# A change to a kernel

A Trainium2 kernel in raw Bass. Each change is traced through the code before it is run; then its result is given, and at the end why.

## The inputs

From the reference program:

~~~python
kernel_name = 'mk_perceiver_d2_seqx_r4_59ca26'
~~~

The reference program's inputs, by name, type and shape:

~~~text
x: float32 [4, 256, 256]
ctx_1024: float32 [4, 4096, 256]
mask_BxSxS2_ik1: int32 [4, 256, 4096]
L0_xattn_Wq: float32 [1024, 256]
L0_xattn_bq: float32 [1024]
L0_xattn_Wk: float32 [1024, 256]
L0_xattn_bk: float32 [1024]
L0_xattn_Wv: float32 [1024, 256]
L0_xattn_bv: float32 [1024]
L0_xattn_Wo: float32 [256, 1024]
L0_xattn_bo: float32 [256]
L0_attn_in_w: float32 [1024, 256]
L0_attn_conv_w: float32 [512, 1, 4]
L0_attn_conv_b: float32 [512]
L0_attn_xproj_w: float32 [48, 512]
L0_attn_dt_w: float32 [512, 16]
L0_attn_dt_b: float32 [512]
L0_attn_A_log: float32 [512, 16]
L0_attn_D: float32 [512]
L0_attn_out_w: float32 [256, 512]
L0_ffn_norm_gamma: float32 [256]
L0_ffn_slot_norm_gamma: float32 [256]
L0_ffn_slot_embeds: float32 [8, 128, 256]
L0_ffn_w1: float32 [8, 256, 1024]
L0_ffn_b1: float32 [8, 1024]
L0_ffn_w2: float32 [8, 1024, 256]
L0_ffn_b2: float32 [8, 256]
L1_xattn_Wq: float32 [256, 256]
L1_xattn_bq: float32 [256]
L1_xattn_Wk: float32 [256, 256]
L1_xattn_bk: float32 [256]
L1_xattn_Wv: float32 [256, 256]
L1_xattn_bv: float32 [256]
L1_xattn_Wo: float32 [256, 256]
L1_xattn_bo: float32 [256]
L1_attn_Wq: float32 [256, 256]
L1_attn_bq: float32 [256]
L1_attn_Wk: float32 [256, 256]
L1_attn_bk: float32 [256]
L1_attn_Wv: float32 [256, 256]
L1_attn_bv: float32 [256]
L1_attn_Wo: float32 [256, 256]
L1_attn_bo: float32 [256]
L1_ffn_w_gate: float32 [768, 256]
L1_ffn_w_up: float32 [768, 256]
L1_ffn_w_down: float32 [256, 768]
~~~

## The kernel

This version passes the check below. Parts that the changes do not touch are left out, as marked.

~~~python
from collections import namedtuple
from contextlib import ExitStack
import concourse.bass as bass
from concourse import mybir
F32 = mybir.dt.float32
F32R = mybir.dt.float32r
BF16 = mybir.dt.bfloat16
I32 = mybir.dt.int32
ALU = mybir.AluOpType
ACT = mybir.ActivationFunctionType
AX = mybir.AxisListType
P = 128
BANK = 512
B = 4
S = 256
D = 256
S2 = 4096
KD = D // P
QT = S // P
# ... lines 20 to 36 left out
        return (scope or self.ctx).enter_context(self.nc.sbuf_tensor(name, shape, dt, side=side))
# ... lines 38 to 47 left out
def setup(k):
    k.X = k.sb("x_residual", [P, NT, D])
    k.PS = k.ctx.enter_context(k.nc.psum_tensor("psum", [P, 8, BANK], F32))
# ... lines 51 to 55 left out
    k.Y = k.sb("y_normed", [P, NT, D])
    k.YT = k.sb("y_transposed", [P, KD, TOK])
# ... lines 58 to 64 left out
    k.sp.dma_start(k.X[:], k.dram["x"].rearrange("b (q p) d -> p (b q) d", p=P)).then_inc(k.io.x_in, 16)
# ... lines 66 to 73 left out
    for engine in (k.pe, k.act, k.dve, k.pool):
        engine.wait_ge(k.io.constants, 1)
def first_stats_dve(k):
    k.dve.wait_ge(k.io.x_in, 16)
    for t in range(NT):
        k.dve.bn_stats(k.stats[:, t, :], k.X[:, t, :]).then_inc(k.ln.stats, 1)
def norm_dve(k, l):
# ... lines 81 to 87 left out
    for t in range(NT):
        k.dve.tensor_scalar(k.Y[:, t, :], k.X[:, t, :], k.mv[:, t, 0:1], k.rstd[:, t:t + 1],
                            ALU.subtract, ALU.mult).then_inc(k.ln.y, 1)
# ... lines 91 to 102 left out
def yt_dve(k, n):
    for g in range(NT // 4):
        k.dve.wait_ge(k.ln.yt_pe, 4 * n + KD * g + 1)
        k.dve.tensor_copy(k.YT[:, 0, 4 * g * P:4 * (g + 1) * P], k.PS[:, KD * g, :]).then_inc(k.ln.yt_dve, 1)
def yt_act(k, n):
    for g in range(NT // 4):
        k.act.wait_ge(k.ln.yt_pe, 4 * n + KD * g + 2)
        k.act.copy(k.YT[:, 1, 4 * g * P:4 * (g + 1) * P], k.PS[:, KD * g + 1, :]).then_inc(k.ln.yt_act, 1)
# ... lines 111 to 144 left out
    t["peaks"], t["sums"] = sb("chunk_peaks", [P, 2, CH]), sb("piece_sums", [P, 2, XW_PIECES])
# ... lines 146 to 153 left out
def wide_sp(k, t, s, ctxT_in, ctxN_in):
    sp, d = k.sp, k.dram
    def load_words(b, c):
        sp.dma_start(t["raw"](b, c), d["ctxT"][b].rearrange("(k p) s -> p k s", p=P)[
            :, :, c * BANK:(c + 1) * BANK]).then_inc(ctxT_in[c], 16)
# ... lines 159 to 204 left out
def wide_pe(k, t, s, ctxT_in, ctxN_in):
    pe, PS, HK = k.pe, k.PS, XW_HK
# ... lines 207 to 221 left out
    def turn(i, c):
# ... lines 223 to 226 left out
        for j in range(JC):
            at = c * BANK + j * P
# ... lines 229 to 311 left out
def wide_act(k, t, s, ctxT_in, ctxN_in):
    act, PS, d = k.act, k.PS, k.dram
    def et_copy(i, c):
# ... lines 315 to 317 left out
        act.copy(t["ET"][:, 0, :, :], PS[:, 3, :].rearrange("p (j q) -> p j q", j=JC)).then_inc(s.et_act, 1)
    def exponentials(i, piece):
        if piece == 0:
            act.wait_ge(s.neg, i + 1)
            if i >= 2:
                act.wait_ge(s.rinv, i - 1)
        part = t["E"][:, i % 2, piece * S2 // XW_PIECES:(piece + 1) * S2 // XW_PIECES]
        act.activation(part, part, ACT.Exp, bias=t["neg"][:, i:i + 1],
                       accum_out=t["sums"][:, i % 2, piece:piece + 1]).then_inc(s.exp, 1)
# ... lines 327 to 366 left out
def wide_dve(k, t, s, ctxT_in, ctxN_in):
    dve, PS, HK = k.dve, k.PS, XW_HK
# ... lines 369 to 374 left out
    def scores(i):
        dve.wait_ge(s.filled, i + 1)
        dve.wait_ge(s.mask, 16 * (i + 1))
        for c in range(CH):
# ... lines 379 to 382 left out
            dve.tensor_reduce(t["peaks"][:, i % 2, c:c + 1], t["E"][:, i % 2, cols], AX.X, ALU.max).then_inc(s.peak, 1)
    def row_peak(i):
        dve.wait_ge(s.peak, CH * (i + 1))
        dve.tensor_reduce(t["neg"][:, i:i + 1], t["peaks"][:, i % 2, :], AX.X, ALU.max, negate=True).then_inc(s.neg, 1)
    def reciprocal_sum(i):
        dve.wait_ge(s.exp, XW_PIECES * (i + 1))
        dve.tensor_reduce(t["total"][:, i:i + 1], t["sums"][:, i % 2, :], AX.X, ALU.add).then_inc(s.total, 1)
# ... lines 390 to 401 left out
    def added(i):
        dve.wait_ge(s.o_pe, i + 1)
        dve.wait_ge(s.plus, i + 1)
        dve.tensor_tensor(k.X[:, i, :], k.X[:, i, :], PS[:, 7, 0:D], ALU.add).then_inc(s.x, 1)
        dve.wait_ge(s.x, i + 1)
        dve.bn_stats(k.stats[:, i, :], k.X[:, i, :]).then_inc(k.ln.stats, 1)
# ... lines 408 to 431 left out
    dve.tensor_reduce(t["dot"][:], t["biases"][:], AX.X, ALU.add).then_inc(s.bias_dot, 1)
# ... lines 433 to 440 left out
    for half in range(TOK // BANK):
        cols = slice(half * BANK, (half + 1) * BANK)
        for c in range(KD):
# ... lines 444 to 447 left out
            dve.tensor_tensor(t["qT"][:, 1, c, cols], t["q_raw"][:, c, :], t["qT"][:, 0, c, cols].bitcast(F32),
                              ALU.subtract).then_inc(s.q_lo, 1)
    dve.wait_ge(s.small_pe, 1)
    dve.tensor_scalar(t["small"][:], PS[:, 5, 0:NT], t["beta"][:, 0:1], -XW_SCALE, ALU.add, ALU.mult).then_inc(s.small, 1)
    dve.wait_ge(s.small, 1)
    dve.tensor_scalar(t["fill"][:], t["small"][:], XW_MASKED, None, ALU.add).then_inc(s.small, 1)
    for i in range(NT):
# ... lines 455 to 463 left out
        dve.tensor_tensor(t["rowC"][:], PS[:, 5, 0:D], t["bo"][:], ALU.add).then_inc(s.row, 1)
# ... lines 465 to 467 left out
def wide_pool(k, t, s, ctxT_in, ctxN_in):
    def split_low(b, c):
        k.pool.wait_ge(s.ctx_hi, CH * b + c + 1)
        k.pool.tensor_tensor(t["ctxT"][:, c, 1, :, :], t["raw"](b, c), t["ctxT"][:, c, 0, :, :].bitcast(F32),
                             ALU.subtract).then_inc(s.ctx_lo, 1)
# ... lines 473 to 475 left out
    for i in range(NT):
        k.pool.tensor_tensor(k.X[:, i, :], k.X[:, i, :], t["rowC"][:], ALU.add).then_inc(s.plus, 1)
# ... lines 478 to 484 left out
        for engine in (wide_sp, wide_act, wide_pe, wide_dve, wide_pool):
# ... lines 486 to 512 left out
        self.step, self.at = step, 0
# ... lines 514 to 517 left out
def context_sp(k, t, sems):
# ... lines 519 to 523 left out
    def fetch(i):
        for a in range(2):
            sp.dma_start(t["loaded"][:, i % 2, a, :, :], k.ctx_words[i // CH, a].rearrange("(k p) s -> p k s", p=P)[
                :, :, i % CH * BANK:(i % CH + 1) * BANK]).then_inc((s.in0, s.in1)[i % 2], 16)
# ... lines 528 to 546 left out
def context_pool(k, t, sems):
# ... lines 548 to 551 left out
    for n, (w, w2) in enumerate(((t["wk"], t["wk2"]), (t["wv"], t["wv2"]))):
        pool.tensor_copy(w2[:, 0, :, :], w).then_inc(s.words, 1)
        pool.wait_ge(s.words, 2 * n + 2)
        pool.tensor_tensor(w2[:, 1, :, :], w, w2[:, 0, :, :].bitcast(F32), ALU.subtract).then_inc(s.words, 1)
def context_pe(k, t, sems, bank, free):
    s, kp, kr, ks = sems
    pe, PS = k.pe, k.PS
# ... lines 559 to 569 left out
    def values(i, pair):
        free("values", i, pair)
        for j in range(2):
            at = (2 * pair + j) * P
# ... lines 574 to 672 left out
def mixer_numbers():
    at = 0
# ... lines 675 to 688 left out
    MX_USE.update((use, r) for r, use in enumerate(MX_ORDER))
# ... lines 690 to 727 left out
    for at in (0, MX_COPY):
# ... lines 729 to 760 left out
    pe, PS, DT = k.pe, k.PS, MX_DT
# ... lines 762 to 852 left out
def mixer_act(k, t, s, ct, cs):
    act, PS, DT, d = k.act, k.PS, MX_DT, k.dram
# ... lines 855 to 863 left out
    def gates(m):
        for half in range(2):
            act.wait_ge(s.inproj, 2 * m + half + 1)
            act.activation(t["gate"][m - DT][:, half * BANK:(half + 1) * BANK], PS[:, mx_bank(2 * m + half), :],
                           ACT.Silu).then_inc(s.gate, 1)
    def copies(m):
        for half in range(2):
# ... lines 871 to 873 left out
            act.copy(t["xpad"][:, m % 2, 2 * half:2 * half + 2, MX_PAD:],
# ... lines 875 to 903 left out
    def spread(half, q, first):
        for j in range(first, first + MX_NQ):
# ... lines 906 to 909 left out
            act.copy(t["Cb" if of_c else "Bb"][:, n, :], PS[:, mx_bank_of("spread", r), :]).then_inc(s.spread, 1)
# ... lines 911 to 939 left out
def mixer_dve(k, t, s, ct, cs):
    dve, PS, DT = k.dve, k.PS, MX_DT
    norm_dve(k, 1)
    yt_dve(k, 1)
    dve.tensor_tensor(t["pick"][:], k.ident[:, 0:MX_COPY], k.ident[:, MX_COPY:], ALU.add).then_inc(s.word_lo, 1)
# ... lines 945 to 947 left out
    for m in range(DT):
        u = t["U"][:, m, :].rearrange("p (b s) -> p b s", b=B)
        dve.wait_ge(s.xc, 2 * m + 2)
        dve.tensor_scalar(u, t["xpad"][:, m % 2, :, 0:S], t["conv_w"][:, m, 0:1], t["conv_b"][:, m:m + 1],
                          ALU.mult, ALU.add).then_inc(s.tap, 1)
        for j in range(1, MX_TAPS):
            dve.wait_ge(s.tap, MX_TAPS * m + j)
            dve.scalar_tensor_tensor(u, t["xpad"][:, m % 2, :, j:j + S], t["conv_w"][:, m, j:j + 1], u,
                                     ALU.mult, ALU.add).then_inc(s.tap, 1)
    def words(half):
        cols = slice(half * BANK, (half + 1) * BANK)
# ... lines 959 to 962 left out
        dve.tensor_tensor(t["xwords"][MX_COPY:, cols], PS[MX_COPY:, MX_Y, :], t["xwords"][MX_COPY:, cols].bitcast(F32),
                          ALU.subtract).then_inc(s.word_lo, 1)
# ... lines 965 to 977 left out
    def recur(i):
# ... lines 979 to 981 left out
        dve.tensor_tensor_scan(flat, t["decay"][i % MX_DECAYS].rearrange("p n t -> p (n t)"), flat, 0.0,
                               ALU.mult, ALU.add).then_inc(s.scan, 1)
# ... lines 984 to 990 left out
    def added(i):
        h = t["state"][:, i % MX_STATES, :, :]
        dve.wait_ge(s.cmul, i + 1)
        dve.tensor_tensor(h[:, 0, :], h[:, 0, :], h[:, 1, :], ALU.add).then_inc(s.cadd, 1)
    def gated(i):
# ... lines 996 to 1000 left out
        dve.scalar_tensor_tensor(t["U"][:, m, tokens], t["U"][:, m, tokens], t["skip"][:, m:m + 1],
                                 PS[:, MX_Y, :], ALU.mult, ALU.add).then_inc(s.y, 1)
# ... lines 1003 to 1017 left out
    for tile in range(NT):
        dve.wait_ge(s.out, tile + 1)
        dve.tensor_tensor(k.X[:, tile, :], k.X[:, tile, :], PS[:, tile % 2, 0:D], ALU.add).then_inc(s.x, 1)
        dve.wait_ge(s.x, tile + 1)
        dve.bn_stats(k.stats[:, tile, :], k.X[:, tile, :]).then_inc(k.ln.stats, 1)
# ... lines 1023 to 1027 left out
        for engine in (mixer_sp, mixer_pool, mixer_act, mixer_pe, mixer_dve):
# ... lines 1029 to 1095 left out
def moe_pool(k, t, s):
    k.pool.memset(t["EO"][:, :, :, D:], 1.0)
    for e in range(ME_E):
        k.pool.wait_ge(s.w1h, e + 1)
        k.pool.tensor_tensor(t["w1"][:, 1, :, :], t["w1_raw"][:], t["w1"][:, 0, :, :].bitcast(F32),
                             ALU.subtract).then_inc(s.w1l, 1)
        k.pool.wait_ge(s.w2h, e + 1)
        k.pool.tensor_tensor(t["w2"][:, 1, :, :], t["w2_raw"][:], t["w2"][:, 0, :, :].bitcast(F32),
                             ALU.subtract).then_inc(s.w2l, 1)
def moe_pe(k, t, s):
    pe, PS = k.pe, k.PS
# ... lines 1107 to 1115 left out
    def logits(e):
        if e:
            pe.wait_ge(s.lexp, 2 * e)
        for half in range(2):
            for kd in range(KD):
                last = pe.matmul(PS[:, half, :], t["slotsT"][:, kd, e * P:(e + 1) * P],
                                 k.YT[:, kd, half * BANK:(half + 1) * BANK], start=(kd == 0), stop=(kd == KD - 1))
        last.then_inc(s.lpe, 1)
    def turn(n, sources):
        if n >= 2:
            pe.wait_ge(s.tcopy, n - 1)
        for j, src in enumerate(sources):
# ... lines 1128 to 1144 left out
    def slot_inputs(e):
        pe.wait_ge(s.tcopy, me_turn(e) + 2)
        for c in range(KD):
# ... lines 1148 to 1150 left out
            for b in range(B):
                for q in range(QT):
                    last = pe.matmul(PS[:, 6 + use % 2, b * P:(b + 1) * P], k.Y[:, b * QT + q, c * P:(c + 1) * P],
# ... lines 1154 to 1176 left out
    transposed(k.Y, NT, 4)
# ... lines 1178 to 1200 left out
def moe_act(k, t, s):
    act, PS, d = k.act, k.PS, k.dram
    def logits():
        return PS[:, 0:2, :].rearrange("p a n -> p (a n)")
    def split_w1(e):
# ... lines 1206 to 1208 left out
        act.copy(t["w1"][:, 0, :, :], t["w1_raw"][:]).then_inc(s.w1h, 1)
    def split_w2(e):
# ... lines 1211 to 1213 left out
        act.copy(t["w2"][:, 0, :, :], t["w2_raw"][:]).then_inc(s.w2h, 1)
# ... lines 1215 to 1223 left out
    def raw_logits(e):
        act.copy(t["mixT"][:, e, :], logits()).then_inc(s.lexp, 1)
# ... lines 1226 to 1233 left out
    for kind, tiles in enumerate((t["slots"], k.Y)):
# ... lines 1235 to 1243 left out
    for kind, dst in enumerate((t["slotsT"], k.YT)):
        for g in range(NT // 4):
            act.wait_ge(s.st_pe, 4 * kind + KD * g + 2)
            act.copy(dst[:, 1, 4 * g * P:4 * (g + 1) * P], PS[:, 4 * kind + KD * g + 1, :]).then_inc(s.st_act, 1)
# ... lines 1248 to 1267 left out
def moe_dve(k, t, s):
    dve, PS = k.dve, k.PS
    def logits():
        return PS[:, 0:2, :].rearrange("p a n -> p (a n)")
    def fill_weights(e):
        dve.wait_ge(s.lpe, e + 1)
        dve.tensor_reduce(t["fill_neg"][:, e, :], logits().rearrange("p (b s) -> p b s", b=B), AX.X, ALU.max,
# ... lines 1275 to 1287 left out
    def token_peaks():
        for g in range(NT // 4):
            n = me_turn(ME_E) + g
            dve.wait_ge(s.tpe, n + 1)
            dve.tensor_reduce(t["mix_neg"][:, 4 * g:4 * g + 4], PS[:, 4 + n % 2, :].rearrange("p (j q) -> p j q", j=4), AX.X,
                              ALU.max, negate=True).then_inc(s.tcopy, 1)
    def shifted(e):
        if e == 0:
            dve.wait_ge(s.lpe, ME_E + 1)
        dve.tensor_tensor(t["mixT"][:, e, :], t["mixT"][:, e, :], logits(), ALU.add).then_inc(s.mix, 1)
# ... lines 1298 to 1305 left out
    def slot_inputs(e):
        if e:
            dve.wait_ge(s.hpe, ME_HM * e)
        for c in range(KD):
# ... lines 1310 to 1313 left out
            dve.tensor_tensor(t["slot_in"][:, 1, c, :], PS[:, 6 + use % 2, :], t["slot_in"][:, 0, c, :].bitcast(F32),
                              ALU.subtract).then_inc(s.go, 1)
    def hidden(e):
        if e:
            dve.wait_ge(s.gpe, me_out(e - 1, B - 1) + 1)
        for m in range(ME_HM):
# ... lines 1320 to 1323 left out
            dve.tensor_tensor(t["H"][:, 1, m, :], t["H_raw"][:, m % 2, :], t["H"][:, 0, m, :].bitcast(F32),
                              ALU.subtract).then_inc(s.hlo, 1)
            if e == ME_LAST and m % 2:
                shifted(m // 2)
    def output(e, b):
# ... lines 1329 to 1331 left out
        dve.tensor_tensor(t["EO"][:, e, b, 0:D], PS[:, 6 + use % 2, 0:D], t["b2"][:], ALU.add).then_inc(s.go, 1)
# ... lines 1333 to 1341 left out
    for kind, (tiles, weight) in enumerate(((t["slots"], t["slot_gamma"]), (k.Y, t["gamma"]))):
# ... lines 1343 to 1345 left out
    for kind, dst in enumerate((t["slotsT"], k.YT)):
# ... lines 1347 to 1384 left out
XN_PAIRS = XN_HEADS // 2 * XN_GROUPS
XN_W = 32
XN_KT = S2 // P
XN_STEPS = XN_KT // 2
XN_VW = XN_DH + 1
# ... lines 1390 to 1398 left out
XN_N = B * XN_PAIRS
XN_TOP = CH * QT
XN_LEAD = 6
# ... lines 1402 to 1409 left out
def narrow_before(n, step):
# ... lines 1411 to 1419 left out
    if step == 14 and n + 1 < XN_N:
# ... lines 1421 to 1425 left out
def narrow_numbers():
    uses = list(XN_FIRST)
    for n in range(XN_N):
        for step in range(XN_STEPS):
            uses += narrow_before(n, step) + [("exp", n, step, a) for a in range(2)]
    XN_USE.update((use, r) for r, use in enumerate(uses))
narrow_numbers()
# ... lines 1433 to 1438 stand in the diff
    return XN_PAIRS - (b == B - 1)
def narrow_parts(b):
    return (0, P), (1, P if b < B - 1 else XN_END)
def narrow_rows(a, first=0, last=XN_ROWS):
    return slice(a * XN_HALF + first, a * XN_HALF + last)
def narrow_load_keys(k, there, tile, n, half):
# ... lines 1445 to 1447 left out
    for a in range(2):
        head = slice((2 * pair + a) * XN_DH, (2 * pair + a + 1) * XN_DH)
        for at, word in XN_KEY_ROWS:
            k.sp.dma_start(tile[narrow_rows(a, at, at + XN_DH), cols], k.K_words[word, b, head, cols]).then_inc(there, 16)
# ... lines 1452 to 1458 left out
def narrow_tiles(k, scope):
    def sb(name, shape, dt=F32):
        return k.sb("xn_" + name, shape, dt, scope)
    t = {"wq": sb("wq", [P, KD, D]), "bq": sb("bq", [P, KD]), "wo": sb("wo", [P, KD, D]),
         "bo": sb("bo", [P, D]), "bv": sb("bv", [P, KD]), "bvB": sb("bv_all_columns", [P, KD, P]),
         "row": sb("row_constant", [P, D]), "qx": k.Y[:, 0:KD, :], "qw": sb("q_words", [P, 2, KD, S], F32R),
         "Q": sb("q_stack", [P, 2, XN_PAIRS, S], F32R),
         "K": [k.xn_keys] + [sb(f"k_words{i}", [P, S2]) for i in range(1, XN_KSLOTS)], "V": sb("v", [P, 2, XN_KT * 2 * XN_VW + XN_VPAD]),
# ... lines 1467 to 1472 stand in the diff
    t["OT"] = late[:, 20 * S:22 * S].rearrange("p (c s) -> p c s", c=KD)
    t["sums"] = late[:, XN_LATE + FFN_W_SIZE:XN_LATE + FFN_W_SIZE + 2 * S].rearrange("p (i s) -> p i s", i=2)
    t["proj"] = late[:, 22 * S:24 * S].rearrange("p (q d) -> p q d", q=QT)
    return t
# ... lines 1477 to 1483 stand in the diff
    sp, d = k.sp, k.dram
    vs = k.ctx_sems[0].vs
    Rd = k.nc.dram_tensor("rsum_rows", (B, D // XN_DH, S), F32, kind="Internal").ap()
    Qd = k.nc.dram_tensor("q_rows", (2, B, D, S), F32, kind="Internal").ap()
    def load_keys(n, half):
        narrow_load_keys(k, keys[n % XN_KSLOTS][half], t["K"][n % XN_KSLOTS], n, half)
# ... lines 1490 to 1497 left out
    def load_queries(b):
        sp.wait_ge(s.q_out, 32 * (b + 1))
        if b >= 2:
            sp.wait_ge(s.made, XN_USE["exp", XN_PAIRS * (b - 1) - 1, XN_STEPS - 1, 1] + 1)
        for at, word in XN_QUERY_ROWS:
            for a in range(2):
                sp.dma_start(t["Q"][narrow_rows(a, at, at + XN_DH), b % 2, :, :].bitcast(F32),
# ... lines 1505 to 1509 left out
    def head_rows(n):
# ... lines 1511 to 1517 left out
        for a in range(2):
            head = 2 * pair + a
            c, first = head * XN_DH // P, head * XN_DH % P
            for half in range(2):
                at = XN_W * (2 * half + a)
                sp.dma_start(t["O"][first:first + XN_DH, c, half, :], t["sums"][at:at + XN_DH, n % 2, :]
                             ).then_inc(s.o_in, 16)
                sp.dma_start(t["den"][head * XN_SPREAD:(head + 1) * XN_SPREAD, half, :],
                             t["sums"][at + XN_DH:at + XN_VW, n % 2, :].rearrange("o (e s) -> o e s", e=XN_SPREAD)
# ... lines 1527 to 1562 left out
    for n in range(XN_N):
        if n < XN_N - 1:
            head_rows(n)
        if n + 2 < XN_N:
            sp.wait_ge(s.sum, XN_STEPS * (n + 1))
# ... lines 1568 to 1572 left out
        if n + XN_KSLOTS < XN_N:
            sp.wait_ge(s.made, XN_USE["exp", n, XN_STEPS - 1, 1] + 1)
# ... lines 1575 to 1578 left out
def narrow_pool(k, t, sems):
    s = sems[0]
    pool = k.pool
    def query(b):
# ... lines 1583 to 1585 left out
        pool.tensor_tensor(t["qw"][:, 1, :, :], t["qx"][:], t["qw"][:, 0, :, :].bitcast(F32), ALU.subtract
                           ).then_inc(s.qlo, 1)
    def zeros(b):
        if b >= 2:
            pool.wait_ge(s.made, XN_USE["exp", XN_PAIRS * (b - 1) - 1, XN_STEPS - 1, 1] + 1)
        for a in range(2):
            rows = narrow_rows(a, XN_SHIFT, XN_LOW)
# ... lines 1593 to 1598 stand in the diff
            pool.wait_ge(s.made, XN_USE["shift", m - 1] + 1)
        neg = t["neg"][:, m % 2, :].rearrange("p (q a) -> p q a", a=2)
        pool.tensor_copy(t["neg_words"][:, :, :, XN_SHIFT], neg).then_inc(s.words, 1)
        pool.wait_ge(s.words, 2 * m + 1)
        pool.tensor_tensor(t["neg_words"][:, :, :, XN_SHIFT + 1], neg, t["neg_words"][:, :, :, XN_SHIFT].bitcast(F32),
                           ALU.subtract).then_inc(s.words, 1)
    def halves(b):
# ... lines 1606 to 1608 left out
        if b < B - 1:
            pool.tensor_tensor(t["OT"], t["O"][:, :, 0, :], t["O"][:, :, 1, :], ALU.add).then_inc(s.halves, 1)
            return
        for c, rows in narrow_parts(b):
            last = pool.tensor_tensor(t["OT"][0:rows, c, :], t["O"][0:rows, c, 0, :], t["O"][0:rows, c, 1, :], ALU.add)
        last.then_inc(s.halves, 1)
    def choice():
        ident = k.ident[:].rearrange("p (h a w) -> p h a w", h=2, a=2)
        pool.tensor_tensor(t["choice"][:, 0, :, :], ident[:, 0, :, 0:XN_DH], ident[:, 1, :, 0:XN_DH], ALU.add
                           ).then_inc(s.choice, 1)
        ones = [ident[:, h, :, XN_DH:XN_VW].to_broadcast([P, 2, XN_DH]) for h in range(2)]
        pool.tensor_tensor(t["choice"][:, 1, :, :], ones[0], ones[1], ALU.add).then_inc(s.choice, 1)
# ... lines 1621 to 1629 left out
    for c in range(KD):
        last = pool.tensor_scalar(t["bvB"][:, c, :], k.ones[:], t["bv"][:, c:c + 1], None, ALU.mult)
    last.then_inc(s.wide, 1)
    query(1)
    words(0)
# ... lines 1635 to 1644 stand in the diff
            halves(n // XN_PAIRS - 1)
        if n == 0:
            pool.wait_ge(s.taken, XN_USE["row", 0] + 1)
            pool.tensor_tensor(t["row"][:], t["row"][:], t["bo"][:], ALU.add).then_inc(s.row, 1)
        if n + 1 < XN_N:
            words(n + 1)
        if 1 <= n <= NT:
            pool.wait_ge(s.row, 1)
            pool.wait_ge(s.y, n)
            pool.tensor_tensor(k.X[:, n - 1, :], k.X[:, n - 1, :], t["row"][:], ALU.add).then_inc(s.plus, 1)
        if n == CA_FOLD_FROM + CA_FOLDS + 1:
            pool.wait_ge(s.taken, XN_USE["fold", CA_FOLDS - 1] + 1)
            pool.tensor_tensor(k.ca_weights["row"][:], k.ca_weights["row"][:], k.ca_weights["bo"][:], ALU.add
# ... lines 1658 to 1666 left out
def narrow_pe(k, t, sems):
    s, keys, values = sems
    pe, PS, W = k.pe, k.PS, XN_W
# ... lines 1670 to 1685 left out
    def normed(b):
        free("normed", b)
        pe.wait_ge(s.y, QT * (b + 1))
        for c in range(KD):
            for q in range(QT):
                at = (c * QT + q) * P
                last = pe.transpose(PS[:, narrow_bank("normed", b), at:at + P], k.Y[:, b * QT + q, c * P:(c + 1) * P],
                                    k.ident[:])
        last.then_inc(s.made, 1)
    def query(b):
# ... lines 1696 to 1699 left out
        for c in range(KD):
            for kd in range(KD):
                last = pe.matmul(PS[:, narrow_bank("query", b), c * S:(c + 1) * S], t["wq"][:, kd, c * P:(c + 1) * P],
                                 k.YT[:, kd, b * S:(b + 1) * S], start=(kd == 0), stop=(kd == KD - 1))
# ... lines 1704 to 1725 left out
                                 t["wo"][:, c, :], start=(c == 0), stop=(c == KD - 1))
        last.then_inc(s.made, 1)
    def fold(part):
        free("fold", part)
        causal_fold_pe(k, part, PS[:, narrow_bank("fold", part), :], t["bvB"]).then_inc(s.made, 1)
    between = {"normed": normed, "query": query, "row": row_constant, "shift": shift_rows, "projected": projected,
# ... lines 1732 to 1737 stand in the diff
            pe.wait_ge(s.mixed, XN_MIX_TILES)
        if i == 0 and m % XN_PAIRS == 0:
            pe.wait_ge(s.zeros, 2 * (m // XN_PAIRS + 1))
            pe.wait_ge(s.k_ones, 16 * 2 * XN_KSLOTS)
            pe.wait_ge(s.q_in, 96 * (m // XN_PAIRS + 1))
        if i % (XN_TOP // XN_KHALVES) == 0:
            pe.wait_ge(keys[m % XN_KSLOTS][i * XN_KHALVES // XN_TOP], 96 * (m // XN_KSLOTS + 1))
    def maxima(x, a):
        m, c, q = x // XN_TOP, x % XN_TOP // QT, x % QT
        return pe.matmul(PS[:, 2 * (x % 2) + a, :], Q[narrow_rows(a), m // XN_PAIRS % 2, m % XN_PAIRS, q * P:(q + 1) * P],
                         K[m % XN_KSLOTS][narrow_rows(a), c * BANK:(c + 1) * BANK], start=True, stop=True)
    def exponentials(n, step, a, half):
        kt = 2 * step + half
        return pe.matmul(PS[:, narrow_bank("exp", n, step, a), half * S:(half + 1) * S],
                         K[n % XN_KSLOTS][narrow_rows(a), kt * P:(kt + 1) * P],
                         Q[narrow_rows(a), n // XN_PAIRS % 2, n % XN_PAIRS, :], start=True, stop=True)
    def slots(n, step):
        x = XN_STEPS * n + step + XN_TOP + XN_LEAD
        more = x < XN_N * XN_TOP
        if step == 0:
            pe.wait_ge(s.taken, XN_USE["shift", n] + 1)
        for a in range(2):
# ... lines 1760 to 1762 left out
            exponentials(n, step, a, 0)
            if more:
                maxima(x, 1 - a).then_inc(s.top, 1)
            exponentials(n, step, a, 1).then_inc(s.made, 1)
    def weighted(n, step):
# ... lines 1768 to 1775 left out
        for half in range(2):
            for a in range(2):
                at = (2 * (2 * step + half) + a) * XN_VW
                j = 2 * half + a
                last = pe.matmul(PS[W * j:W * (j + 1), XN_ACC, 0:S], t["V"][:, n % 2, at:at + W],
                                 t["weights"][:, step % 4, a, half, :], start=(step == 0), stop=(step == XN_STEPS - 1),
# ... lines 1782 to 1790 left out
    for x in range(XN_TOP + XN_LEAD):
# ... lines 1792 to 1795 left out
        if x == XN_TOP + XN_LEAD - 2:
            shift_rows(0)
        maxima_ready(x)
        for a in range(2):
            maxima(x, a).then_inc(s.top, 1)
# ... lines 1801 to 1805 left out
    for n in range(XN_N):
        for step in range(XN_STEPS):
# ... lines 1808 to 1812 left out
            elif n:
                weighted(n - 1, XN_STEPS + step - 2)
    def last_projected(c):
        if c == 0:
            pe.wait_ge(s.o, B)
        for q in range(QT):
            if c:
                pe.wait_ge(s.last_o, q + 1)
            last = pe.matmul(PS[:, q, 0:D], t["OT"][:, c, q * P:(q + 1) * P], t["wo"][:, c, :], start=(c == 0),
                             stop=(c == KD - 1))
            if c:
                last.then_inc(s.last_pe, 1)
    def chosen():
        pe.wait_ge(s.choice, 2)
        pe.wait_ge(s.acc, XN_N)
        for i in range(2):
            last = pe.matmul(PS[XN_END:, XN_CHOSEN, i * S:(i + 1) * S], t["choice"][:, i, :, :].rearrange("p a n -> p (a n)"),
                             t["sums"][:, (XN_N - 1) % 2, :], start=True, stop=True)
        last.then_inc(s.chosen, 1)
    for step in (XN_STEPS - 2, XN_STEPS - 1):
        weighted(XN_N - 1, step)
    pe.wait_ge(s.top_read, XN_N * XN_TOP)
    chosen()
# ... lines 1836 to 1840 left out
def narrow_act(k, t, sems):
    s, keys, values = sems
    act, PS = k.act, k.PS
# ... lines 1844 to 1850 left out
    def normed(b):
        act.copy(k.YT[:, :, b * S:(b + 1) * S], made("normed", b).rearrange("p (c s) -> p c s", c=KD)).then_inc(s.taken, 1)
# ... lines 1853 to 1862 left out
    def row_constant(_):
        act.copy(t["row"][:], made("row", 0)[:, 0:D]).then_inc(s.taken, 1)
    def shift_rows(m):
        bank = made("shift", m)
        for a in range(2):
            rows = narrow_rows(a, XN_SHIFT, XN_LOW)
            last = act.copy(t["Q"][rows, m // XN_PAIRS % 2, m % XN_PAIRS, :], bank[rows, 0:S])
        last.then_inc(s.taken, 1)
    def projected(b):
# ... lines 1872 to 1874 left out
        act.copy(t["proj"].rearrange("p q d -> p (q d)"), bank).then_inc(s.taken, 1)
    def fold(part):
        causal_fold_act(k, part, made("fold", part)).then_inc(s.taken, 1)
    between = {"normed": normed, "query": query, "row": row_constant, "shift": shift_rows, "projected": projected,
               "fold": fold}
    def exponentials(n, step, a):
        at = XN_STEPS * n + step
        bank = made("exp", n, step, a)
        if a == 0 and at >= 4:
# ... lines 1884 to 1889 stand in the diff
            act.wait_ge(s.o_in, 64 * (n - 1))
            act.wait_ge(s.den_in, 64 * (n - 1))
        act.copy(t["sums"][:, n % 2, :], PS[:, XN_ACC, 0:S]).then_inc(s.acc, 1)
    root(0)
    act.copy(t["ident"][:], k.ident[:]).then_inc(s.ident, 1)
# ... lines 1895 to 1902 left out
    shift_rows(0)
    root(3)
    query(2)
    row_constant(0)
    for n in range(XN_N):
# ... lines 1908 to 1915 stand in the diff
    act.activation(k.loaded[:, 0:1], k.zero[:], ACT.Sqrt)
    ffn_turned_act(k, 0)
def narrow_dve(k, t, sems):
    s, keys, values = sems
    dve, PS = k.dve, k.PS
# ... lines 1921 to 1929 stand in the diff
        dve.tensor_reduce(t["neg"][:, m % 2, :], t["peaks"][:, m % 2, :, :, :].rearrange("p q a c -> p (q a) c"), AX.X,
                          ALU.max, negate=True).then_inc(s.neg, 1)
    def inverted(b):
        den = t["den"][0:2 * narrow_moved(b) * XN_SPREAD, :, :]
        dve.wait_ge(s.den_in, 64 * (XN_PAIRS * b + narrow_moved(b)))
        dve.tensor_tensor(den[:, 0, :], den[:, 0, :], den[:, 1, :], ALU.add).then_inc(s.den, 1)
# ... lines 1936 to 1946 left out
    def projected(b):
        dve.wait_ge(s.taken, XN_USE["projected", b] + 1)
        dve.wait_ge(s.plus, QT * (b + 1))
        x = k.X[:, b * QT:(b + 1) * QT, :]
        dve.tensor_tensor(x, x, t["proj"], ALU.add).then_inc(s.x, 1)
        dve.wait_ge(s.x, b + 1)
        for i in range(b * QT, (b + 1) * QT):
            dve.bn_stats(k.stats[:, i, :], k.X[:, i, :]).then_inc(k.ln.stats, 1)
    def mixed(i):
# ... lines 1956 to 1958 left out
        dve.scalar_tensor_tensor(k.X[:, i, :], PS[:, narrow_mix_bank(i), 0:D], k.moe_mix_r[:, i:i + 1],
                                 k.X[:, i, :], ALU.mult, ALU.add).then_inc(s.mixed, 1)
        dve.wait_ge(s.mixed, i + 1)
        dve.bn_stats(k.stats[:, i, :], k.X[:, i, :]).then_inc(s.stats, 1)
    def normed(b):
# ... lines 1964 to 1971 left out
        for i in tiles:
            dve.tensor_scalar(k.Y[:, i, :], k.X[:, i, :], k.mv[:, i, 0:1], k.rstd[:, i:i + 1], ALU.subtract,
# ... lines 1974 to 1983 left out
    for x in range(XN_N * XN_TOP):
# ... lines 1985 to 1989 left out
        if x % XN_TOP == XN_TOP - 1:
            shift(x // XN_TOP)
        n, step = (x - XN_TOP - XN_LEAD) // XN_STEPS, (x - XN_TOP - XN_LEAD) % XN_STEPS
# ... lines 1993 to 2005 left out
    dve.wait_ge(s.chosen, 1)
    for q in range(QT):
        cols = slice(q * P, (q + 1) * P)
        dve.reciprocal(inverse[:, cols], PS[XN_END:, XN_CHOSEN, S + q * P:S + (q + 1) * P]).then_inc(s.last_den, 1)
        dve.wait_ge(s.last_den, q + 1)
        dve.tensor_tensor(t["OT"][XN_END:, KD - 1, cols], PS[XN_END:, XN_CHOSEN, cols], inverse[:, cols],
                          ALU.mult).then_inc(s.last_o, 1)
    dve.wait_ge(s.plus, NT)
    for q in range(QT):
        i = (B - 1) * QT + q
        dve.wait_ge(s.last_pe, q + 1)
        dve.tensor_tensor(k.X[:, i, :], k.X[:, i, :], PS[:, q, 0:D], ALU.add).then_inc(s.x, 1)
        dve.wait_ge(s.x, B + q)
        dve.bn_stats(k.stats[:, i, :], k.X[:, i, :]).then_inc(k.ln.stats, 1)
# ... lines 2020 to 2024 left out
        for engine in (narrow_sp, narrow_pool, narrow_pe, narrow_act, narrow_dve):
# ... lines 2026 to 2045 left out
def ffn_steps_dve(k, n):
    dve, flat, step, inverse = k.dve, k.ffn_flat[n], k.ffn_steps[0][:, n, :], k.ffn_steps[1][:, n, :]
    blocks = flat.rearrange("p (a c) -> p a c", c=FFN_BLOCK)
    dve.wait_ge(k.fw_load[n], 16)
    dve.tensor_reduce(step, blocks, AX.X, ALU.max, apply_absolute_value=True).then_inc(k.fw.peak, 1)
# ... lines 2051 to 2054 left out
def ffn_rounded_dve(k, n):
    dve, flat, step, inverse = k.dve, k.ffn_flat[n], k.ffn_steps[0][:, n, :], k.ffn_steps[1][:, n, :]
# ... lines 2057 to 2061 left out
    dve.tensor_scalar(flat, flat, FFN_ROUND, None, ALU.add).then_inc(k.fw.raised, 1)
    dve.wait_ge(k.fw.raised, n + 1)
    dve.scalar_tensor_tensor(blocks, blocks, FFN_ROUND, step[:, :, None].to_broadcast(spread), ALU.subtract,
# ... lines 2065 to 2068 left out
FFN_TURN_ROWS, FFN_TURN_BANK, FFN_TURNS = 3, 4, 4
# ... lines 2070 to 2078 left out
def ffn_turned_act(k, n):
    width = FFN_TURN_ROWS * P
    dst = (k.ffn_upT, k.ffn_gateT)[n]
    for i in range(FFN_TURNS):
        c, r0 = i // KD, i % KD * FFN_TURN_ROWS
        k.act.wait_ge(k.fw.turn_pe, FFN_TURNS * n + i + 1)
        k.act.copy(dst[:, c, r0 * P:r0 * P + width], k.PS[:, FFN_TURN_BANK + i, 0:width]).then_inc(k.fw.turned, 1)
CA_HIDDEN = -3.0e38
# ... lines 2087 to 2135 left out
def causal_fold_act(k, part, bank):
    act, w = k.act, k.ca_weights
    if part < KD:
        act.mul(w["u"][:, part:part + 1], bank[:, D:D + 1], CA_SCALE)
        return act.copy(w["G"][:, part, :], bank[:, 0:D])
    if part < 4:
        act.copy(w["wq"][:, part % KD, D:D + 1], w["u"][:, part % KD:part % KD + 1])
        return act.copy(w["wq"][:, part % KD, 0:D], bank[:, 0:D])
    if part == 4:
        return act.copy(w["row"][:], bank[:, 0:D])
# ... lines 2146 to 2151 left out
            "both": k.ca_weights["both"], "causal": sb("causal", [P, 2 * P]), "q": sb("q", [P, KD, TOK]),
            "V": sb("v", [P, NT, D + 1]), "A": sb("weights", [P, NT, S]), "AT": sb("weights_transposed", [P, NT, S]),
            "neg": sb("neg_max", [P, NT]), "total": sb("sum", [P, NT]), "rsum": sb("rsum", [P, NT])}
def causal_sems(k):
    return k.sems("ca", "cleared mask q_pe q v_pe v score_pe masked neg exp rsum at_pe at o_pe plus x")
def causal_pool(k, t, s):
# ... lines 2158 to 2163 left out
    k.pool.tensor_scalar(t["causal"][:], t["causal"][:], t["both"][:, 0:1], None, ALU.add).then_inc(s.mask, 1)
def causal_pe(k, t, s):
    pe, PS = k.pe, k.PS
    def queries(half):
        for c in range(KD):
# ... lines 2169 to 2174 left out
            for kd in range(KD):
                last = pe.matmul(PS[:, ca_query_bank(half, c), :], t["G"][:, kd, c * P:(c + 1) * P],
                                 k.YT[:, kd, half * BANK:(half + 1) * BANK], start=(kd == 0), stop=(kd == KD - 1))
            last.then_inc(s.q_pe, 1)
    def values(i):
# ... lines 2180 to 2185 left out
        for kd in range(KD):
            last = pe.matmul(PS[:, ca_bank(CA_V, i), 0:D + 1], k.YT[:, kd, i * P:(i + 1) * P], t["H"][:, kd, :],
                             start=(kd == 0), stop=(kd == KD - 1))
        last.then_inc(s.v_pe, 1)
    def scores(i):
        keys, at = ca_keys(i), (i - i % QT) * P
# ... lines 2192 to 2196 left out
        for kd in range(KD):
            last = pe.matmul(PS[:, ca_bank(CA_S, i), 0:keys], t["q"][:, kd, i * P:(i + 1) * P],
                             k.YT[:, kd, at:at + keys], start=(kd == 0), stop=(kd == KD - 1))
# ... lines 2200 to 2209 left out
    def outputs(i):
        tiles = i % QT + 1
        pe.wait_ge(s.at, i + 1)
# ... lines 2213 to 2239 left out
def causal_act(k, t, s):
    act, PS = k.act, k.PS
    def query(half, c):
        act.wait_ge(s.q_pe, KD * half + c + 1)
        act.activation(t["q"][:, c, half * BANK:(half + 1) * BANK], PS[:, ca_query_bank(half, c), :], ACT.Identity,
                       bias=t["cq"][:, c:c + 1], scale=CA_SCALE).then_inc(s.q, 1)
    def values(i):
        act.wait_ge(s.v_pe, i + 1)
        act.copy(t["V"][:, i, :], PS[:, ca_bank(CA_V, i), 0:D + 1]).then_inc(s.v, 1)
    def exponentials(i):
        keys = ca_keys(i)
        act.wait_ge(s.neg, i + 1)
        act.activation(t["A"][:, i, 0:keys], t["A"][:, i, 0:keys], ACT.Exp, bias=t["neg"][:, i:i + 1],
                       accum_out=t["total"][:, i:i + 1]).then_inc(s.exp, 1)
# ... lines 2254 to 2261 left out
    for i in range(CA_HT):
        exponentials(i)
# ... lines 2264 to 2267 left out
    for i in range(CA_HT, NT):
        exponentials(i)
    act.activation(k.loaded[:, 2:3], k.zero[:], ACT.Sqrt)
def causal_dve(k, t, s):
    dve, PS = k.dve, k.PS
    def masked(i):
# ... lines 2274 to 2276 left out
        dve.scalar_tensor_tensor(t["A"][:, i, 0:keys], PS[:, ca_bank(CA_S, i), 0:keys], t["V"][:, i, D:D + 1],
                                 t["causal"][:, 2 * P - keys:], ALU.add, ALU.add).then_inc(s.masked, 1)
        dve.wait_ge(s.masked, i + 1)
        dve.tensor_reduce(t["neg"][:, i:i + 1], t["A"][:, i, 0:keys], AX.X, ALU.max, negate=True).then_inc(s.neg, 1)
    def turned(i):
        keys = ca_keys(i)
        dve.wait_ge(s.at_pe, i + 1)
        dve.tensor_copy(t["AT"][:, i, 0:keys], PS[:, ca_bank(CA_AT, i), 0:keys]).then_inc(s.at, 1)
# ... lines 2285 to 2288 left out
    def outputs(i):
# ... lines 2290 to 2292 left out
        dve.scalar_tensor_tensor(k.X[:, i, :], PS[:, ca_bank(CA_O, i), 0:D], t["rsum"][:, i:i + 1], k.X[:, i, :], ALU.mult,
                                 ALU.add).then_inc(s.x, 1)
        dve.wait_ge(s.x, i + 1)
        dve.bn_stats(k.stats[:, i, :], k.X[:, i, :]).then_inc(k.ln.stats, 1)
# ... lines 2297 to 2300 left out
    for i in range(NT):
        dve.tensor_tensor(k.X[:, i, :], k.X[:, i, :], t["row"][:], ALU.add).then_inc(s.plus, 1)
# ... lines 2303 to 2324 left out
        for engine in (causal_pool, causal_pe, causal_act, causal_dve):
# ... lines 2326 to 2328 left out
ML_HALVES = TOK // BANK
# ... lines 2330 to 2335 left out
def mlp_tiles(k, scope):
    def sb(name, shape, dt=F32):
        return k.sb("ml_" + name, shape, dt, scope)
    return {"upT": k.ffn_upT, "gateT": k.ffn_gateT, "downT": k.ffn_downT,
            "peak": sb("peak", [P, 5, ML_IT]), "top": sb("top", [P, 5]),
# ... lines 2341 to 2343 left out
def mlp_sems(k):
    return k.sems("ml", "down_pe down gate_pe gate up_pe up peak_y peak_gate peak_up peak_act peak_out top diagonal "
                        "most_pe most step inverse scale unit r_y q_y r_gate q_gate r_up q_up r_act r_out q_out sg sr sq gated "
                        "product out x")
def mlp_pe(k, t, s):
    pe, PS = k.pe, k.PS
# ... lines 2350 to 2354 left out
    def projected(call, m, wT, made):
        for half in range(ML_HALVES):
            for kd in range(KD):
                last = pe.matmul(PS[:, ml_bank(call + half), :], wT[:, kd, m * P:(m + 1) * P],
                                 k.YT[:, kd, half * BANK:(half + 1) * BANK], start=(kd == 0), stop=(kd == KD - 1))
# ... lines 2360 to 2404 left out
def mlp_act(k, t, s):
    act, PS = k.act, k.PS
# ... lines 2407 to 2409 left out
    def projected(call, first, out, made, there):
        for half in range(ML_HALVES):
            act.wait_ge(made, call + half + 1)
            act.mul(out[:, half * BANK:(half + 1) * BANK], PS[:, ml_bank(first + call + half), :],
# ... lines 2414 to 2423 left out
    for m in range(ML_IT):
        act.wait_ge(s.down_pe, m + 1)
        act.copy(t["downT"][:, m, :], PS[:, ML_DOWN_BANK + m % ML_DOWN_BANKS, 0:D]).then_inc(s.down, 1)
    for g in range(NT // 4):
        for c in range(KD):
            act.wait_ge(k.ln.yt_pe, 4 * 3 + KD * g + c + 1)
            rounded(k.YT[:, c, g * BANK:(g + 1) * BANK], PS[:, KD * g + c, :], 0, s.r_y)
# ... lines 2431 to 2447 left out
def mlp_dve(k, t, s):
    dve, PS = k.dve, k.PS
    peak, scales, unit = t["peak"], t["scales"], t["unit"]
    def largest(n, m, v, there):
        dve.tensor_reduce(peak[:, n, m:m + 1], v, AX.X, ALU.max, apply_absolute_value=True).then_inc(there, 1)
    def scale_of(n, parts, there, of=None):
        dve.wait_ge(there, parts)
        dve.tensor_reduce(t["top"][:, n:n + 1], peak[:, n, 0:parts], AX.X, ALU.max).then_inc(s.top, 1)
        dve.wait_ge(s.top, n + 1)
        if n:
            dve.wait_ge(s.most_pe, n)
        dve.tensor_scalar(t["diagonal"][:], k.ident[:], t["top"][:, n:n + 1], None, ALU.mult).then_inc(s.diagonal, 1)
        dve.wait_ge(s.most_pe, n + 1)
        dve.tensor_reduce(t["most"][:, n:n + 1], PS[:, ml_peak_bank(n), 0:P], AX.X, ALU.max).then_inc(s.most, 1)
# ... lines 2462 to 2479 left out
    def whole(v, made, n, there):
        dve.wait_ge(made, n + 1)
        dve.tensor_scalar(v, v, FFN_ROUND, None, ALU.subtract).then_inc(there, 1)
# ... lines 2483 to 2489 left out
    for g in range(KD):
        largest(0, g, k.Y[:, 4 * g:4 * (g + 1), :].rearrange("p t d -> p (t d)"), s.peak_y)
    scale_of(0, KD, s.peak_y)
    for g in range(NT // 4):
        for c in range(KD):
            whole(k.YT[:, c, g * BANK:(g + 1) * BANK], s.r_y, KD * g + c, s.q_y)
# ... lines 2496 to 2534 left out
    for i in range(NT):
        dve.wait_ge(s.out, i + 1)
        dve.scalar_tensor_tensor(k.X[:, i, :], PS[:, i, 0:D], scales[:, 4, 0:1], k.X[:, i, :], ALU.mult,
                                 ALU.add).then_inc(s.x, 1)
# ... lines 2539 to 2541 left out
        for engine in (mlp_pe, mlp_act, mlp_dve):
# ... lines 2543 to 2545 left out
def store(k, x_done):
    for b in range(B):
        k.sp.wait_ge(x_done, QT * (b + 1))
        k.sp.dma_start(k.out[b].rearrange("(q p) d -> p q d", p=P), k.X[:, b * QT:(b + 1) * QT, :]).then_inc(k.io.x_out, 16)
# ... lines 2550 to 2596 left out
~~~

## The check

Each version is built for the chip and then run in the instruction-level simulator with its race detector on. The run must end, and the outputs must be finite and agree with the reference within bounds. A version can fail by a data race, a semaphore race, a deadlock, NaN or inf, wrong values, a read of memory that it has not written, or a refusal by the build. The simulator fills memory that was never written with NaN and refuses most reads of bytes that still belong to an earlier tile. The race detector takes semaphore waits and drains, with what follows from them, as order. Queue order serves between TensorE's matmuls and transposes, except in the row-tile case below; on another engine it does not order a compute instruction's write after an earlier compute instruction's read, whatever the distance. It also counts as data races, when nothing orders them, two engines on one PSUM bank and 32-partition quadrant, reads included; two matmuls from different row tiles of one tiling mode into one bank and quadrant; and two Pool instructions in which different Q7 cores both read or both write the same 16 partitions, the cores being counted from each operand's start partition. A wait on an engine's compute instruction covers its earlier compute instructions. Most reads of SBUF or PSUM bytes last written under another tensor's name are refused, padding included.

## Change 1, to the kernel above

~~~diff
--- before.py
+++ after.py
@@ -1433,6 +1433,14 @@
 def narrow_bank(*use):
     return XN_EXP_BANK + XN_USE[use] % XN_EXP_BANKS
 XN_LATE = 24 * S
+XN_SIDE_FROM, XN_SIDE_STEPS, XN_SIDES, XN_SIDE_END = 4, (0, 3, 6, 9), 2, 64
+XN_SIDE_OPS = 3 * (BANK // XN_SIDE_END).bit_length() - 3
+XN_HUGE = 3.0e38
+def narrow_side(x):
+    return x // XN_TOP >= XN_SIDE_FROM and x % XN_TOP in XN_SIDE_STEPS
+XN_SIDE_OF = {x: i for i, x in enumerate(filter(narrow_side, range(XN_N * XN_TOP)))}
+def narrow_sides_upto(m):
+    return len(XN_SIDE_STEPS) * max(m + 1 - XN_SIDE_FROM, 0)
 def narrow_mix_bank(i):
     return 3 if i in (1, 3, 5) else XN_ACC
 def narrow_moved(b):
@@ -1467,6 +1475,9 @@
          "peaks": sb("peaks", [P, 2, QT, 2, CH]),
          "neg": sb("neg_max", [P, 2, QT * 2]), "neg_words": sb("neg_words", [P, QT, 2, XN_HALF], F32R),
          "choice": sb("choice", [P, 2, 2, XN_DH]), "ident": sb("identity_words", [P, P], F32R), "den": sb("denominators", [P, 2, S // XN_SPREAD]), "rsum": k.Y[:, 0:KD, :]}
+    t["side"] = k.Y[:, KD:KD + 4, :].rearrange("p (i t) d -> p i (t d)", i=XN_SIDES)
+    t["gap"] = k.Y[:, KD + 4, :]
+    t["sides"] = k.YT[:, 0, 0:2 * BANK].rearrange("p (i q j n) -> p i q j n", i=2, q=QT, n=XN_SIDE_END)[:, :, :, 0:2, :]
     late = k.moe_mixT[:].rearrange("p e s -> p (e s)")
     t["weights"] = late[:, 0:16 * S].rearrange("p (i a t s) -> p i a t s", i=4, a=2, t=2)
     t["O"] = late[:, 16 * S:20 * S].rearrange("p (c i s) -> p c i s", c=KD, i=2)
@@ -1477,7 +1488,7 @@
 def narrow_sems(k):
     s = k.sems("xn", "mix_pe mix_r mixed stats aggr root rstd y wq k_ones weights pads zeros made taken qlo q_out q_in top top_read "
                      "neg words sum acc o_in den_in r_out r_in halves den ident o wide row plus x "
-                     "choice chosen last_den last_o last_pe")
+                     "choice chosen last_den last_o last_pe side larger side_read")
     return s, [k.xn_keys_in] + [k.sem_row(f"xn_keys{slot}_", XN_KHALVES) for slot in range(1, XN_KSLOTS)], k.sem_row("xn_values", 2)
 def narrow_sp(k, t, sems):
     s, keys, values = sems
@@ -1593,6 +1604,27 @@
             pool.tensor_copy(t["Q"][rows, b % 2, :, :].rearrange("p r s -> p (r s)"),
                              k.zero[rows, 0:1].to_broadcast([XN_LOW - XN_SHIFT, XN_PAIRS * S])).then_inc(s.zeros, 1)
             pool.wait_ge(s.zeros, 2 * b + a + 1)
+    def larger(x):
+        i, m, c, q = XN_SIDE_OF[x], x // XN_TOP, x % XN_TOP // QT, x % QT
+        at, width = i * XN_SIDE_OPS, BANK // 2
+        pool.wait_ge(s.side, i + 1)
+        if m >= XN_SIDE_FROM + 2:
+            pool.wait_ge(s.side_read, QT * (m - 1 - XN_SIDE_FROM))
+        if at:
+            pool.wait_ge(s.larger, at)
+        z = t["side"][:, i % XN_SIDES, :]
+        while width >= XN_SIDE_END:
+            low, high, gap = z[:, 0:width], z[:, width:2 * width], t["gap"][:, 0:width]
+            pool.tensor_tensor(gap, low, high, ALU.subtract).then_inc(s.larger, 1)
+            pool.wait_ge(s.larger, at + 1)
+            pool.tensor_scalar(gap, gap, XN_HUGE, 0.0, ALU.min, ALU.max).then_inc(s.larger, 1)
+            pool.wait_ge(s.larger, at + 2)
+            z = high if width > XN_SIDE_END else t["sides"][:, m % 2, q, XN_SIDE_STEPS.index(x % XN_TOP) // QT, :]
+            pool.tensor_tensor(z, high, gap, ALU.add).then_inc(s.larger, 1)
+            at += 3
+            if width > XN_SIDE_END:
+                pool.wait_ge(s.larger, at)
+            width //= 2
     def words(m):
         pool.wait_ge(s.neg, m + 1)
         if m:
@@ -1635,10 +1667,14 @@
     query(2)
     choice()
     for n in range(XN_N):
+        for i in XN_SIDE_STEPS if XN_SIDE_FROM <= n + 1 < XN_N else ():
+            larger(XN_TOP * (n + 1) + i)
         if n == XN_QUERY_3:
             query(B - 1)
         if n % XN_PAIRS == 1 and 0 < n // XN_PAIRS < B - 1:
             pool.wait_ge(s.words, 2 * (n + 1))
+            if n + 1 >= XN_SIDE_FROM:
+                pool.wait_ge(s.larger, XN_SIDE_OPS * narrow_sides_upto(n + 1))
             pool.wait_ge(s.plus, min(n - 1, NT))
             zeros(n // XN_PAIRS + 1)
         if n and n % XN_PAIRS == 0:
@@ -1732,6 +1768,8 @@
                "fold": fold}
     def maxima_ready(x):
         m, i = x // XN_TOP, x % XN_TOP
+        if x - 2 in XN_SIDE_OF:
+            pe.wait_ge(s.side, XN_SIDE_OF[x - 2] + 1)
         if x >= 2:
             pe.wait_ge(s.top_read, x - 1)
         elif x == 1:
@@ -1884,6 +1922,12 @@
             act.wait_ge(s.sum, at - 3)
         act.activation(t["weights"][:, step % 4, a, :, :], bank.rearrange("p (t s) -> p t s", t=2), ACT.Exp,
                        scale=XN_SCALE).then_inc(s.taken, 1)
+    def side(x):
+        i = XN_SIDE_OF[x]
+        act.wait_ge(s.top, 2 * x + 1)
+        if i >= XN_SIDES:
+            act.wait_ge(s.larger, XN_SIDE_OPS * (i - XN_SIDES + 1))
+        act.copy(t["side"][:, i % XN_SIDES, :], PS[:, 2 * (x % 2) + 1, :]).then_inc(s.side, 1)
     def accumulated(n):
         act.wait_ge(s.sum, XN_STEPS * (n + 1))
         if n >= 2:
@@ -1908,8 +1952,10 @@
         for step in range(XN_STEPS):
             for kind, which in narrow_before(n, step):
                 between[kind](which)
-            for a in range(2):
-                exponentials(n, step, a)
+            exponentials(n, step, 0)
+            if XN_STEPS * n + step + XN_TOP + XN_LEAD in XN_SIDE_OF:
+                side(XN_STEPS * n + step + XN_TOP + XN_LEAD)
+            exponentials(n, step, 1)
             if step == 1 and n:
                 accumulated(n - 1)
     accumulated(XN_N - 1)
@@ -1921,9 +1967,20 @@
     def maxima(x):
         m, c, q = x // XN_TOP, x % XN_TOP // QT, x % QT
         dve.wait_ge(s.top, 2 * (x + 1))
+        if narrow_side(x):
+            dve.tensor_reduce(t["peaks"][:, m % 2, q, 0, c:c + 1], PS[:, 2 * (x % 2), :], AX.X, ALU.max
+                              ).then_inc(s.top_read, 1)
+            return
         dve.tensor_reduce(t["peaks"][:, m % 2, q, :, c], PS[:, 2 * (x % 2):2 * (x % 2) + 2, :], AX.X, ALU.max
                           ).then_inc(s.top_read, 1)
     def shift(m):
+        if m >= XN_SIDE_FROM:
+            dve.wait_ge(s.larger, XN_SIDE_OPS * narrow_sides_upto(m))
+            for q in range(QT):
+                chunks = [i // QT for i in XN_SIDE_STEPS if i % QT == q]
+                dve.tensor_reduce(t["peaks"][:, m % 2, q, 1, chunks[0]:chunks[1] + 1:chunks[1] - chunks[0]],
+                                  t["sides"][:, m % 2, q, :, :], AX.X, ALU.max).then_inc(s.side_read, 1)
+            dve.wait_ge(s.side_read, QT * (m + 1 - XN_SIDE_FROM))
         dve.wait_ge(s.top_read, XN_TOP * (m + 1))
         if m >= 2:
             dve.wait_ge(s.words, 2 * (m - 1))
~~~

### Trace

1. The hunks in order.
 - Constants: `XN_SIDE_FROM` 4, steps (0, 3, 6, 9), `XN_SIDE_OPS`, `XN_SIDE_OF`.
 - Tiles: `side` is Y tiles 2 to 5, `gap` is Y tile 6, `sides` is a view of YT column block 0.
 - Semaphores `side`, `larger`, `side_read`.
 - Pool: `larger(x)`, called at the top of pair loop `n`, and a wait before `zeros`.
 - PE: a wait on `s.side` in `maxima_ready`.
 - ACT: `side(x)` between the two exponentials of a step.
 - DVE: `maxima` reads one bank for side steps; `shift` adds two reduces.

2. Constants. S2 = 4096 and BANK = 512 suggest CH = 8, so XN_TOP = 16; XN_STEPS = 16. `512 // 64` is 8, whose bit length is 4, so XN_SIDE_OPS = 9. The loop takes widths 256, 128, 64 with three increments each, which is 9. The heads imply XN_PAIRS = 8 and XN_N = 32, although the defining line is left out.

3. Shapes. `side` becomes [P, 2, 512]. `sides` comes from 1024 columns with i = 2, q = 2, n = 64, so j = 4, cut to 2. Steps 0, 3, 6, 9 have (c, q) = (0,0), (1,1), (3,0), (4,1), and `index // QT` gives j = 0, 0, 1, 1, so each goes to its own place. In `shift`, q = 0 gives chunks [0, 3] and slice 0:4:3; q = 1 gives [1, 4] and 1:5:3. The reduce of [P, 2, 64] along X writes [P, 2]. The remaining odd-a peaks come from the ordinary branch, so all of them are written.

4. Does the tree compute a maximum? `gap = max(min(low - high, 3e38), 0)`, then `high + gap`. This is max(low, high) up to rounding. It serves only as a softmax shift, applied alike to numerator and denominator, so the rounding cancels. All operands are SBUF fp32 on Pool, and PSUM is read only by ACT and DVE, so engine access is legal.

5. Does ACT read the right bank at the right time? In `slots`, a = 0 issues `maxima(x, 1 - a)`, so the a = 1 bank is written first and raises `s.top` to 2x+1. `act.wait_ge(s.top, 2 * x + 1)` then guards a read of `2 * (x % 2) + 1`. The prologue, in the other order, covers only x < 22, whose m is at most 1. DVE concurrently reads bank `2 * (x % 2)`, a different bank. The next PE write to ACT's bank is at x+2, held by `pe.wait_ge(s.side, XN_SIDE_OF[x - 2] + 1)`, beside the old `top_read` wait.

6. Double buffer of `side`. i = 2 (x = 70) waits `larger` ≥ 9, i = 3 waits 18: exactly the end of the user two back. Pool waits `s.side >= i + 1` before reading. Inside the tree each write is followed by a wait before its reader, and the next `larger` starts with `wait_ge(s.larger, at)`, which closes the reuse of `gap`.

7. Reuse of `sides`. m = 6 writes slot 0 again after `side_read` ≥ QT*(6-1-4) = 2, the two reduces of shift(4). m = 7 waits 4. DVE reads after `larger` ≥ 9*4*(m-3): 36 for m = 4, 9*112 = 1008 for m = 31. Does larger(16*31 + 9) exist? Pool calls it at n = 30; i runs to 111, whose last value is 1008.

8. `peaks` on DVE: can the reduces overwrite slot m%2 while the reduce of shift(m-2) is still reading? Queue order does not serve on DVE. `s.larger` for m is raised after Pool's words(m-1), which waited `s.neg, m`, and so follows that reduce. The final reduce waits both `side_read` and `top_read`.

9. Deadlock. ACT reaches side x at position x - 22. For m = 4: x = 64 and 67 at n = 2, steps 10 and 13, with both buffers free; x = 70 and 73 at n = 3, steps 0 and 3, needing larger(64) and larger(67) at Pool's n = 3. Pool must first finish n = 2: words(3) needs neg of shift(3), whose last x = 63 is issued at n = 2 step 9. Nothing there needs ACT's n = 3. DVE shift(4) then waits the four trees, whose inputs are produced by step 3, while x = 79 is at step 9. Pool's words(4) follows and PE shift(4) is at step 14. No cycle appears.

10. A middle and a late trip. At n = 8 Pool performs larger(144..153) before `halves(0)`, which needs ACT's accumulated(7) at n = 8 step 1. ACT step 0 needs only the earlier tree, which Pool has issued ahead of `halves`. At n = 9 the added wait is for m up to 10, which the same Pool iteration already raised. m = 31 runs at n = 30, with ACT sides at n = 29 and 30. At n = 31 nothing is called.

11. Are Y tiles 2 to 6 and YT free? ACT's first write follows `s.top` 129 from PE, and a wait on a PE instruction covers its earlier transposes and queries, which follow DVE's `s.y`. Blocks 0 to 2 are queried around the prologue (`query(2)` stands before ACT's pair loop). Block 3 uses Y tiles 6 and 7 and YT columns 768 onward; its normed(3) and query(3) uses are placed by `narrow_before`, whose deciding lines, with XN_QUERY_3, are left out. `gap` is first written after x = 64 (n = 2 step 10), and YT column 768 first by x = 83, after n = 3 step 13. The prologue already runs `root(3)`, so an early placement fits, yet it is not shown.

12. After the layer. `norm_dve` writes Y after DVE has waited all 1008 increments, covering Pool and, through it, ACT. The YT copies wait `yt_pe`, which depends on `ln.y` and thus covers DVE's last reads of `sides`. `rsum` and `qx` use only Y tiles 0 and 1. No allocation grows; three semaphores are added, whose total is not shown.

13. Weighing. The banks, counts, shapes and slot reuse agree. The riskiest new access is Pool's write of `gap` and `sides` over block 3's normed data; the printed chain through `s.side` and `s.top` orders it if PE issued block 3 earlier, which unseen lines decide. The forecast is a pass.

Verdict before the run: it passes the check (chance of passing: 74 in 100).

### Result

The version passed the check. It also gave the right result on a Trainium2 chip.

## Why change 1 passed

A near version failed with a data race:

~~~text
RaceCondition: Serialization hazard (Pool instruction with Q7 core 2 reading SBUF partitions 32-47 then Pool instruction with Q7 core 0 reading SBUF partitions 32-47): the earlier instruction is Pool instruction #437 and engine Pool is only synchronized with Pool instructions through #436 when the current instruction issues; two Q7 cores both reading, or both writing, the same 16 SBUF partitions at the same time can corrupt data and hang the Pool engine (seen on trn2 hardware). Make the Pool engine wait for the earlier instruction's completion before it issues the current one.
Earlier instruction:
[cut]
~~~

From that version to this one:

~~~diff
--- before.py
+++ after.py
@@ -1674,4 +1674,6 @@
         if n % XN_PAIRS == 1 and 0 < n // XN_PAIRS < B - 1:
             pool.wait_ge(s.words, 2 * (n + 1))
+            if n + 1 >= XN_SIDE_FROM:
+                pool.wait_ge(s.larger, XN_SIDE_OPS * narrow_sides_upto(n + 1))
             pool.wait_ge(s.plus, min(n - 1, NT))
             zeros(n // XN_PAIRS + 1)
~~~

The weakest place is on Pool, where `zeros` follows `larger`. Each tree ends with `pool.tensor_tensor(z, high, gap, ALU.add)`, and `if width > XN_SIDE_END` means nothing waits for that last add inside the tree. It covers 128 partitions from start 0, so core 2 reads partitions 32-47.

`zeros` then copies `k.zero[rows, 0:1]`, with rows from `narrow_rows(a, XN_SHIFT, XN_LOW)`. Cores count from the operand's start partition, so a start of 32 gives partitions 32-47 to core 0. The value of XN_SHIFT is not printed, but the message fits 32.

In the near version `s.words` and `s.plus` cover only older Pool work. The message has Pool synchronized through #436 and not #437: likely the clamp, which the tree waits for, and the last add.

The added `pool.wait_ge(s.larger, XN_SIDE_OPS * narrow_sides_upto(n + 1))` closes this. If XN_PAIRS is 8, it waits for 252 at n = 9 and 540 at n = 17, exactly the final add of the trees just issued. Before the change no tree stood ahead of `zeros`, and the `s.words` and `s.plus` waits covered the printed Pool work there. The rule comes from the check and the message; the Trainium skill adds that consecutive Pool instructions are no barrier between cores.

The trace in hindsight. The forecast was right, but no step saw why the wait before `zeros` is there: two Pool instructions with different start partitions were never compared. Step 13 names block 3's data as the riskiest access instead.

Step 10 is false in "which the same Pool iteration already raised": that iteration has only issued the trees. The 252nd increment (28 trees of 9) lands when the last add completes, and the wait exists for that.

The other counts hold on recount: 9 increments a tree, 112 trees, 1008 in all, 9 and 18 for `side`, 2 and 4 for `side_read`, x = 83 at n = 3 step 13.

Step 2 is false in "although the defining line is left out": `XN_PAIRS = XN_HEADS // 2 * XN_GROUPS` and `XN_N = B * XN_PAIRS` are printed, and only the values of XN_HEADS and XN_GROUPS are not. Steps 2, 9, 10 and 11 lean on left-out lines: those two values, the step of PE's shift, and block 3's placement. The pass settles the block 3 doubt for the checker, and the semaphore total for the build.

To carry over. When Pool work over all partitions is added ahead of a Pool instruction whose operands start at another partition, check that a wait covers the added work's last instruction. A wait on older Pool work does not order the two.
